# A change to a kernel

A Trainium2 kernel in raw Bass. Each change is traced through the code before it is run; then its result is given, and at the end why.

## The inputs

From the reference program:

~~~python
kernel_name = 'mk_gnn_preln_d1_gnn_r64_586c95'
~~~

The reference program's inputs, by name, type and shape:

~~~text
x: float32 [100000, 160]
src: int32 [25000]
dst: int32 [25000]
edge_attr_3: float32 [25000, 3]
edge_attr_64: float32 [25000, 64]
L0_gnn_W_skip0: float32 [64, 96]
L0_gnn_W_skip1: float32 [32, 32]
L0_gnn_W_nl0: float32 [64, 64]
L0_gnn_W_nl1: float32 [32, 32]
L0_gnn_W_fc1: float32 [64, 64]
L0_gnn_W_fc2: float32 [64, 224]
L0_gnn_W_out_s: float32 [96, 96]
L0_gnn_W_out_v: float32 [128, 32]
~~~

## The kernel

This version passes the check below. Parts that the changes do not touch are left out, as marked.

~~~python
from contextlib import ExitStack
import concourse.bass as bass
from concourse import mybir
ALU = mybir.AluOpType
ACT = mybir.ActivationFunctionType
F32 = mybir.dt.float32
F16 = mybir.dt.float16
BF16 = mybir.dt.bfloat16
I32 = mybir.dt.int32
AX_X = mybir.AxisListType.X
P = 128
EPS = 1e-5
def gnn_layer(nc, x, src, dst, edge_vec, edge_feat_t, w_skip0, w_skip1, w_nl0, w_nl1,
              w_fc1, w_fc2, w_out_s, w_out_v, out):
    N, F = x.shape
    S = w_skip0.shape[0]
    V = w_skip1.shape[0]
    SG = w_skip0.shape[1]
    W = w_fc2.shape[1]
    Z = SG + 3 * V
    assert (S, V, F, SG, W) == (64, 32, 160, 96, 224)
    ET, NT = src.shape
    GE = 4
    NG = NT // GE
    EF = w_fc1.shape[0]
    assert NT % GE == 0 and NT % 8 == 0
    G = 8
    MN = P * G
    NM = -(-N // MN)
    LAST_P = (N - (NM - 1) * MN) // G
    assert N % G == 0
    BPM = G // 2
    NB = NM * BPM
    CAP = P
    MW = 200
    LOCAL, NODE = Z, Z + 1
    TP = 2 * P + 3 * V
    TS = 256
    messages = nc.dram_tensor("messages", (1 + ET * NT, MW), F32).ap()
    with ExitStack() as ctx:
        def sb(name, shape, dt=F32):
            return ctx.enter_context(nc.sbuf_tensor(name, shape, dt))
        def sem(name):
            return ctx.enter_context(nc.semaphore(name))
# ... lines 45 to 73 left out
        most = sb("most", [ET, 1])
        most_i = sb("most_i", [ET, 1], I32)
        wsk_a = sb("wsk_a", [P, SG + 2 * V])
        wsk_z = sb("wsk_z", [P, 4 * V])
        wnl_a = sb("wnl_a", [P, S + 2 * V])
        wnl_z = sb("wnl_z", [P, 4 * V])
        wfc1 = sb("wfc1", [2 * EF, 2 * EF])
        wfc2 = sb("wfc2", [2 * EF, W])
        wo_a = sb("wo_a", [P, V + SG])
        wo_b = sb("wo_b", [P, SG + 3 * V])
        wo_c = sb("wo_c", [3 * V, 3 * V])
        BR = 8
        bin_hot = sb("bin_hot", [ET, BR, NB], BF16)
# ... lines 87 to 91 left out
        D = 4
# ... lines 93 to 96 left out
        U = 4
# ... lines 98 to 103 left out
        with ExitStack() as msg_ctx:
            def sb_msg(name, shape, dt=F32):
                return msg_ctx.enter_context(nc.sbuf_tensor(name, shape, dt))
# ... lines 107 to 118 left out
            tp = sb_msg("tp", [ET, 2, GE, 3 * P])
            xvh = sb_msg("xvh", [ET, GE, 3, V])
            dot = sb_msg("dot", [ET, 2, GE, V])
            w4xv = sb_msg("w4xv", [ET, GE, 3, V])
            cr_a = sb_msg("cr_a", [ET, GE, 3, V])
            cr_b = sb_msg("cr_b", [ET, GE, 3, V])
            tpt = sb_msg("tpt", [P, 2, 3 * ET])
        RC = 10
        NC = NT // RC
        CREDIT = 2 * RC
        again = sb("again", [ET, 2, RC, MW])
        rel = sb("rel", [ET, 2, RC])
        macro_base = sb("macro_base", [ET, 1])
        iota_key = sb("iota_key", [ET, MN])
        key_hot = sb("key_hot", [ET, 2, MN])
        slot_m = sb("slot_m", [P, U, BPM], I32)
        mg = sb("mg", [P, U, BPM, MW])
        hot = sb("hot", [P, 2, BPM, 2 * P])
        off = sb("off", [P, 2 * P])
        nt_a = sb("nt_a", [P, 2, 4 * P])
        nt_z = sb("nt_z", [P, 2, P])
        sg = sb("sg", [P, 2, 4, SG])
        ob = sb("ob", [P, U, G, F])
        s_in = sem("s_in")
        s_pad = sem("s_pad")
        s_w = sem("s_w")
        s_clr = sem("s_clr")
        s_const = sem("s_const")
        s_gp_steps = sem("s_gp_steps")
        s_dve_steps = sem("s_dve_steps")
        s_tab = sem("s_tab")
        s_sqrt = sem("s_sqrt")
        s_wready = sem("s_wready")
        s_row0 = sem("s_row0")
        s_held = sem("s_held")
        b_hot = sem("b_hot")
        b_pre = sem("b_pre")
        b_rank = sem("b_rank")
        b_off = sem("b_off")
        b_slot = sem("b_slot")
        b_row = sem("b_row")
        b_const = sem("b_const")
        b_tab = sem("b_tab")
# ... lines 162 to 190 left out
        e_m = sem("e_m")
        e_msb = sem("e_msb")
        e_st = [sem("e_st0"), sem("e_st1")]
        class Nodes:
            def __init__(self, name):
                self.x = [sem(f"{name}_x{u}") for u in range(U)]
                self.idx = sem(f"{name}_idx")
                self.g = [sem(f"{name}_g{u}") for u in range(U)]
                self.c = sem(f"{name}_c")
                self.var = sem(f"{name}_var")
                self.pw = sem(f"{name}_pw")
                self.ln = sem(f"{name}_ln")
                self.norm = sem(f"{name}_norm")
                self.norm_d = sem(f"{name}_norm_d")
                self.t = sem(f"{name}_t")
                self.ht = sem(f"{name}_ht")
                self.hot = sem(f"{name}_hot")
                self.off = sem(f"{name}_off")
                self.hot_a = sem(f"{name}_hot_a")
                self.z = sem(f"{name}_z")
                self.sg = sem(f"{name}_sg")
                self.mul = sem(f"{name}_mul")
                self.res = sem(f"{name}_res")
                self.st = [sem(f"{name}_st{u}") for u in range(U)]
        OPEN, ROUNDS = "open", "rounds"
        main = Nodes("n")
        redo = Nodes("r")
        r_iota = sem("r_iota")
        r_key = sem("r_key")
        r_m = [sem("r_m0"), sem("r_m1")]
        r_rel = sem("r_rel")
        r_base = sem("r_base")
        r_used = sem("r_used")
        weight_loads = [(wfc2[0:EF, :], w_fc2), (wfc2[EF:2 * EF, :], w_fc2)]
        for j in range(2):
            part = slice(EF * j, EF * j + EF)
            weight_loads.append((wfc1[part, part], w_fc1))
        weight_loads += [(wo_a[0:S, V:V + SG], w_out_s[0:S, :]), (wo_a[S:2 * S, 0:V], w_out_v[0:S, :]),
                         (wo_b[3 * V:4 * V, 0:SG], w_out_s[S:S + V, :]),
                         (wsk_a[0:S, 0:SG], w_skip0), (wnl_a[0:S, 0:S], w_nl0)]
        for j in range(3):
            part = slice(V * j, V * j + V)
            weight_loads += [(wo_b[part, SG + V * j:SG + V * j + V], w_out_v[S:S + V, :]),
                             (wo_c[part, part], w_out_v[S + V:S + 2 * V, :])]
        for j in range(2):
            rows = slice(S + V * j, S + V * j + V)
            weight_loads += [(wsk_a[rows, SG + V * j:SG + V * j + V], w_skip1),
                             (wnl_a[rows, S + V * j:S + V * j + V], w_nl1)]
        for j in range(4):
            cols = slice(V * j, V * j + V)
            weight_loads += [(wsk_z[j:P:4, cols], w_skip1), (wnl_z[j:P:4, cols], w_nl1)]
        def wait(eng, s, value):
            if not (isinstance(value, int) and value <= 0):
                eng.wait_ge(s, value)
        def earlier(q, b, depth, per):
            return q // depth * per if isinstance(q, int) else (q - b) * (per // depth)
        def edge_tiles(eng, body):
            def round_b(q):
                for k in range(BR):
                    body(q * BR + k, k)
            round_b(0)
            with eng.Fori(1, NT // BR - 1) as q:
                round_b(q)
            round_b(NT // BR - 1)
        def tile_exists(t):
            return not isinstance(t, int) or 0 <= t < NT
        def groups(eng, body):
            loops = (NG - 3 - D) // D
            for q in range(D):
                body(q, q % D)
            with eng.Fori(0, loops) as r:
                for b in range(D):
                    body(D * r + (D + b), b)
            for q in range(D * (loops + 1), NG + 3):
                body(q, q % D)
        def within(q):
            return not isinstance(q, int) or 0 <= q < NG
        def chunks(eng, body):
            with eng.Fori(0, NC // 2) as r:
                body(2 * r, 0)
                body(2 * r + 1, 1)
        def macros(eng, body):
            full = (NM - 4 - U) // U
            for i in range(U):
                body(i, i % U)
            with eng.Fori(0, full) as r:
                for u in range(U):
                    body(U * r + (U + u), u)
            for i in range(U + U * full, NM):
                body(i, i % U)
        def macro_exists(i):
            return not isinstance(i, int) or 0 <= i < NM
        with ExitStack() as psum_ctx:
            def ps(name, shape, dt=F32):
                return psum_ctx.enter_context(nc.psum_tensor(name, shape, dt))
# ... lines 286 to 299 left out
            q_tz = [bank[1][:, 0:P], bank[1][:, 512:512 + P]]
            q_z = [bank[2 + h][:, :].rearrange("p (t c) -> p t c", c=TS) for h in range(2)]
            block = psum_ctx.enter_context(nc.Block())
            @block.sync
            def _(sp):
# ... lines 305 to 312 left out
                def store_msgs(p, b):
                    sp.wait_ge(e_fix, p + 1)
                    rows = messages[bass.ds(p * (GE * ET) + 1, GE * ET), :]
                    sp.dma_start(rows.rearrange("(t p) c -> p t c", p=ET), msg[:, b, :, V:V + MW]).then_inc(e_st[b], 16)
                def load_f(q, c):
                    wait(sp, e_h1, q - 1)
                    sp.dma_start(ef[:, c, :], edge_feat_t[bass.ds(q * (2 * EF), 2 * EF), :]).then_inc(e_f[c], 16)
                load_f(0, 0)
                def round_e(q, b):
                    if within(q + 1):
                        load_f(q + 1, 1 - b % 2)
                    if within(q - 3):
                        store_msgs(q - 3, 1 - b % 2)
                def nodes(n, every, parts=(OPEN, ROUNDS)):
                    def load_x(i, u):
                        rows = x[bass.ds(i * MN, MN), :].rearrange("(p g) f -> p g f", g=G)
                        sp.dma_start(xb[:, u, :, :], rows).then_inc(n.x[u], 16)
                    def load_last(u):
                        rows = x[(NM - 1) * MN:N, :].rearrange("(p g) f -> p g f", g=G)
                        sp.dma_start(xb[0:LAST_P, u, :, :], rows).then_inc(n.x[u], 16)
                    def store_o(i, u):
                        sp.wait_ge(n.res, i + 1)
                        if isinstance(i, int) and i == NM - 1:
                            rows = out[(NM - 1) * MN:N, :].rearrange("(p g) f -> p g f", g=G)
                            sp.dma_start(rows, ob[0:LAST_P, u, :, :]).then_inc(n.st[u], 16)
                        else:
                            rows = out[bass.ds(i * MN, MN), :].rearrange("(p g) f -> p g f", g=G)
                            sp.dma_start(rows, ob[:, u, :, :]).then_inc(n.st[u], 16)
                    if OPEN in parts:
                        load_x(0, 0)
                        load_x(1, 1)
                        load_x(2, 2)
                    if ROUNDS not in parts:
                        return
                    def round_n(i, u):
                        if macro_exists(i - 1):
                            store_o(i - 1, (u + 3) % U)
                        if isinstance(i, int) and i + 3 == NM - 1:
                            load_last((u + 3) % U)
                        elif macro_exists(i + 3):
                            load_x(i + 3, (u + 3) % U)
                        if every:
                            def chunk(k, b):
                                sp.wait_ge(r_used, RC * (i * NC + k - 1) + CREDIT)
                                rows = messages[bass.ds(k * (RC * ET) + 1, RC * ET), :]
                                sp.dma_start(again[:, b, :, :], rows.rearrange("(t p) c -> p t c", p=ET)
                                             ).then_inc(r_m[b], 16)
                            chunks(sp, chunk)
                    macros(sp, round_n)
                    store_o(NM - 1, (NM - 1) % U)
                    for u in range(U):
                        sp.wait_ge(n.st[u], 16 * len(range(u, NM, U)))
                nodes(main, False, (OPEN,))
                groups(sp, round_e)
# ... lines 367 to 371 left out
            def _(pool):
# ... lines 373 to 386 left out
                def rows_of(q, b):
                    wait(pool, e_x[b], earlier(q, b, D, 64))
                    pool.tensor_copy(dst_g[:, b, :], dst_i[:, bass.ds(q * GE, GE)]).then_inc(e_idx, 1)
                def gathers(q, b):
                    wait(pool, e_norm, q - D + 1)
                    pool.wait_ge(e_idx, q + 1)
                    pool.sem_inc(s_held, 1)
                    for t in range(GE):
                        pool.indirect_dma_start(xg[:, b, t, :], None, x[:, :],
                                                bass.IndirectOffsetOnAxis(ap=dst_g[:, b, t:t + 1], axis=0)
                                                ).then_inc(e_x[b], 16)
                def scales(q, b):
                    pool.wait_ge(e_var, q + 1)
                    pool.tensor_tensor(e_rstd[:, b, :], e_sum[:, b, 4, :], neg_half[0:ET, 0:GE], ALU.pow).then_inc(e_pw, 1)
# ... lines 401 to 405 left out
                def tile_b(t, k):
                    wait(pool, b_tab, t - GE + 1)
                    pool.wait_ge(b_rank, t + 1)
                    pool.sem_inc(s_held, 1)
                    pool.tensor_scalar(slot_r[:, k % GE, :], iota_slot[0:ET, :], rank[:, k:k + 1], row_no[:, 0:1],
                                       ALU.is_equal, ALU.mult).then_inc(b_row, 1)
# ... lines 412 to 416 left out
                def round_e(q, b):
# ... lines 418 to 423 left out
                    if within(q - 1):
# ... lines 425 to 430 left out
                        pool.tensor_tensor(cr_a[:, :, 2, :], w4xv[:, :, 0, :],
                                           h[:, :, 1:2].to_broadcast((ET, GE, V)), ALU.mult).then_inc(e_gp, 1)
                    if isinstance(q, int) and q == NG:
                        nodes(main, False, (OPEN,))
                def nodes(n, every, parts=(OPEN, ROUNDS)):
                    def rows_of(i, u):
                        wait(pool, n.g[u], earlier(i, u, U, 64))
                        pool.tensor_copy(slot_m[:, u, :], slots_i[:, bass.ds(i * BPM, BPM)]).then_inc(n.idx, 1)
                    def fetch(i, u):
                        wait(pool, n.z, 2 * (i - U) + 2)
                        pool.wait_ge(n.idx, i + 1)
                        pool.sem_inc(s_held, 1)
                        for k in range(BPM):
                            pool.indirect_dma_start(mg[:, u, k, :], None, messages[:, :],
                                                    bass.IndirectOffsetOnAxis(ap=slot_m[:, u, k:k + 1], axis=0)
                                                    ).then_inc(n.g[u], 16)
                    def ln_n(i, u):
                        pool.wait_ge(n.var, i + 1)
                        pool.tensor_tensor(n_rstd[:, u, :], n_sum[:, u, 4, :], neg_half[:, :], ALU.pow).then_inc(n.pw, 1)
                    if OPEN in parts:
                        ln_n(0, 0)
                        ln_n(1, 1)
                    if ROUNDS not in parts:
                        return
                    if not every:
                        for i in range(U):
                            rows_of(i, i)
                        fetch(0, 0)
                        fetch(1, 1)
                    def round_n(i, u):
                        if macro_exists(i + 2):
                            if not every:
                                fetch(i + 2, (u + 2) % U)
                            ln_n(i + 2, (u + 2) % U)
                        if macro_exists(i + 4) and not every:
                            rows_of(i + 4, u)
                    macros(pool, round_n)
# ... lines 468 to 478 left out
            def _(dve):
                steps = [0]
                def link(ins):
                    steps[0] += 1
                    ins.then_inc(s_dve_steps, 1)
                    dve.wait_ge(s_dve_steps, steps[0])
                for t in (wfc1, wo_a, wo_b, wo_c, wsk_a, wsk_z, wnl_a, wnl_z, row0, zeros_w):
                    dve.memset(t[:], 0.0)
                dve.memset(msg[:, :, :, V + NODE + 1:V + MW], 0.0)
# ... lines 488 to 495 left out
                link(dve.tensor_tensor(vec_sq[:], vec[:], vec[:], ALU.mult))
                link(dve.tensor_tensor(vec_d2[:], vec_sq[:, :, 0], vec_sq[:, :, 1], ALU.add))
                dve.tensor_tensor(vec_d2[:], vec_d2[:], vec_sq[:, :, 2], ALU.add).then_inc(s_tab, 1)
                dve.tensor_copy(iota_bin[:], iota_i[:, 0:NB])
                dve.tensor_copy(iota_slot[:], iota_i[:, 0:CAP])
                dve.tensor_copy(iota_local[:], iota_i[:, 0:2 * P])
                link(dve.tensor_scalar(tmp_a[:], src_i[:], 10, 2, ALU.logical_shift_right, ALU.logical_shift_left))
                link(dve.tensor_scalar(tmp_b[:], src_i[:], 1, BPM - 1, ALU.logical_shift_right, ALU.bitwise_and))
                link(dve.tensor_tensor(bin_of[:], tmp_a[:], tmp_b[:], ALU.add))
                link(dve.tensor_scalar(tmp_a[:], src_i[:], 3, P - 1, ALU.logical_shift_right, ALU.bitwise_and))
                link(dve.tensor_scalar(tmp_b[:], src_i[:], 1, 7, ALU.bitwise_and, ALU.logical_shift_left))
                link(dve.tensor_tensor(place_of[:, :, 0], tmp_a[:], tmp_b[:], ALU.add))
                dve.tensor_copy(place_of[:, :, 1], src_i[:])
                dve.tensor_copy(tile_no[:], iota_i[0:ET, 0:NT])
                link(dve.tensor_copy(row_no[:], row_i[:]))
                def layer_norm(rows, stat, sums, chain, base, done, meanwhile=(None, None)):
                    for t in range(rows.shape[1]):
                        last = dve.bn_stats(stat[:, t, :], rows[:, t, :])
                    last.then_inc(chain, 1)
                    dve.wait_ge(chain, base + 1)
                    dve.tensor_tensor(sums[:, 0, :], stat[:, :, 1], stat[:, :, 4], ALU.subtract)
                    dve.tensor_tensor(sums[:, 1, :], stat[:, :, 2], stat[:, :, 5], ALU.add)
                    dve.tensor_tensor(sums[:, 2, :], stat[:, :, 1], stat[:, :, 4], ALU.add).then_inc(chain, 1)
                    if meanwhile[0]:
                        meanwhile[0]()
                    dve.wait_ge(chain, base + 2)
                    dve.tensor_tensor(sums[:, 3, :], sums[:, 0, :], sums[:, 0, :], ALU.mult)
                    dve.tensor_scalar(sums[:, 1, :], sums[:, 1, :], 1.0 / F, EPS, ALU.mult, ALU.add).then_inc(chain, 1)
                    if meanwhile[1]:
                        meanwhile[1]()
                    dve.wait_ge(chain, base + 3)
                    dve.scalar_tensor_tensor(out=sums[:, 4, :], in0=sums[:, 3, :], scalar=0.25,
                                             in1=sums[:, 1, :], op0=ALU.mult, op1=ALU.add).then_inc(done, 1)
                def shift(bias, sums, rstd):
                    return dve.scalar_tensor_tensor(out=bias, in0=sums[:, 2, :], scalar=-0.5, in1=rstd,
                                                    op0=ALU.mult, op1=ALU.mult)
                def shift_e(q, b):
                    dve.wait_ge(e_pw, q + 1)
                    shift(e_bias[:, b, :], e_sum[:, b, :, :], e_rstd[:, b, :]).then_inc(e_ln, 1)
                def stats_e(q, b):
                    dve.wait_ge(e_x[b], earlier(q, b, D, 64) + 64)
                    wait(dve, e_norm, q - D + 1)
                    layer_norm(xg[0:ET, b, :, :], e_stat[:, b, :, :], e_sum[:, b, :, :], e_sums, 3 * q, e_var)
                dve.memset(most[:], 0.0)
                dve.tensor_scalar(neg_tile[:], tile_no[:], -1.0, None, ALU.mult).then_inc(b_const, 1)
                def bins_of(t, k):
                    wait(dve, b_tab, t - BR + 1)
                    dve.tensor_scalar(bin_hot[:, k, :], iota_bin[0:ET, :], bin_of[:, bass.ds(t, 1)], None,
                                      ALU.is_equal).then_inc(b_hot, 1)
                for t in range(4):
# ... lines 546 to 549 left out
                def tile_b(t, k):
                    wait(dve, b_rank, t - 1)
                    dve.wait_ge(b_pre, t + 1)
                    dve.tensor_tensor_reduce(out=rank_junk[:, k % 2, :], in0=bin_hot[:, k, :], in1=p_cnt[k % 2], scale=1.0,
                                             scalar=0.0, op0=ALU.mult, op1=ALU.add,
                                             accum_out=rank[:, k:k + 1]).then_inc(b_rank, 1)
                    if tile_exists(t + 4):
                        bins_of(t + 4, (k + 4) % BR)
# ... lines 558 to 563 left out
                dve.scalar_tensor_tensor(out=slots_i[:], in0=p_tile, scalar=float(ET), in1=tab_row[:],
                                         op0=ALU.mult, op1=ALU.add).then_inc(b_fin, 1)
                def products(p, c):
                    w = w_sb[:, c, :, :]
                    h3 = hat[:, bass.ds(p * GE, GE), 0:3].unsqueeze(3)
                    h = hat[:, bass.ds(p * GE, GE), :]
                    dve.wait_ge(e_wsb, p + 1)
# ... lines 571 to 573 left out
                    wait(dve, e_tt, GE * (p - 1))
                    dve.tensor_tensor(w4xv[:], w[:, :, W - V:W].unsqueeze(2).to_broadcast((ET, GE, 3, V)),
                                      p_xv, ALU.mult).then_inc(e_w4xv, 1)
                    dve.tensor_tensor(xvh[:], h3.to_broadcast((ET, GE, 3, V)), p_xv, ALU.mult).then_inc(e_dot, 1)
                    dve.tensor_tensor(tp[:, c, :, 0:2 * S].rearrange("p t (j k) -> p t j k", j=2),
                                      w[:, :, 0:2 * S].rearrange("p t (j k) -> p t j k", j=2),
                                      p_xs.unsqueeze(2).to_broadcast((ET, GE, 2, S)), ALU.mult)
                    dve.tensor_tensor(tp[:, c, :, P:P + 3 * V].rearrange("p t (i k) -> p t i k", i=3),
                                      w[:, :, 2 * S:2 * S + V].unsqueeze(2).to_broadcast((ET, GE, 3, V)),
                                      p_xv, ALU.mult).then_inc(e_px, 1)
                    dve.wait_ge(e_dot, 3 * p + 1)
                    dve.tensor_tensor(dot[:, 0, :, :], xvh[:, :, 0, :], xvh[:, :, 1, :], ALU.add).then_inc(e_dot, 1)
                    dve.wait_ge(e_w4xv, p + 1)
                    dve.tensor_tensor(cr_b[:, :, 0, :], w4xv[:, :, 2, :], h[:, :, 1:2].to_broadcast((ET, GE, V)), ALU.mult)
                    dve.wait_ge(e_dot, 3 * p + 2)
                    dve.tensor_tensor(dot[:, 1, :, :], dot[:, 0, :, :], xvh[:, :, 2, :], ALU.add).then_inc(e_dot, 1)
                    dve.tensor_tensor(cr_b[:, :, 1:3, :], w4xv[:, :, 0:2, :],
                                      h[:, :, 2:4].unsqueeze(3).to_broadcast((ET, GE, 2, V)), ALU.mult).then_inc(e_cross, 1)
                    dve.wait_ge(e_dot, 3 * p + 3)
                    dve.tensor_tensor(tp[:, c, :, P + 3 * V:2 * P], dot[:, 1, :, :],
# ... lines 594 to 598 left out
                def complete(p, c):
                    h3 = hat[:, bass.ds(p * GE, GE), 0:3].unsqueeze(3).to_broadcast((ET, GE, 3, V))
                    v = msg[:, c, :, V + SG:V + Z].rearrange("p t (i k) -> p t i k", i=3)
                    dve.wait_ge(e_msb, 2 * p + 2)
                    wait(dve, e_fix, p)
                    dve.tensor_tensor(hu[:], msg[:, c, :, 0:V].unsqueeze(2).to_broadcast((ET, GE, 3, V)), h3,
                                      ALU.mult).then_inc(e_hu, 1)
                    dve.tensor_copy(msg[:, c, :, V + LOCAL:V + NODE + 1], place_of[:, bass.ds(p * GE, GE), :])
                    dve.wait_ge(e_hu, p + 1)
                    dve.tensor_tensor(v, v, hu[:], ALU.add).then_inc(e_fix, 1)
                def round_e(q, b):
                    if within(q + 1):
                        shift_e(q + 1, (b + 1) % D)
                    if within(q + 2):
                        stats_e(q + 2, (b + 2) % D)
                    if within(q - 3):
                        complete(q - 3, (b + 1) % 2)
                    if within(q - 1):
                        products(q - 1, (b + 1) % 2)
                    if isinstance(q, int) and q == NG:
                        nodes(main, False, (OPEN,))
                def nodes(n, every, parts=(OPEN, ROUNDS)):
                    def stats_n(i, u, meanwhile=(None, None)):
                        dve.wait_ge(n.x[u], earlier(i, u, U, 16) + 16)
                        wait(dve, n.norm, 2 * (i - U) + 2)
                        wait(dve, n.norm_d, 2 * (i - U) + 2)
                        layer_norm(xb[:, u, :, :], n_stat[:, u, :, :], n_sum[:, u, :, :], n.c, 3 * i, n.var,
                                   meanwhile)
                    def hot_n(i, u, bins=range(BPM - 1)):
                        if 0 in bins:
                            dve.wait_ge(n.g[u], earlier(i, u, U, 64) + 64)
                            wait(dve, n.z, 2 * (i - 2) + 2)
                        for k in bins:
                            last = dve.tensor_scalar(hot[:, u % 2, k, :], iota_local[:], mg[:, u, k, LOCAL:LOCAL + 1],
                                                     None, ALU.is_equal)
                        if BPM - 2 in bins:
                            last.then_inc(n.hot, 1)
                    def gate(i, u, h):
                        if h == 0:
                            wait(dve, n.st[u], earlier(i, u, U, 16))
                        dve.wait_ge(n.sg, 2 * i + h + 1)
                        z = q_z[h]
                        o = ob[:, u, 4 * h:4 * h + 4, :]
                        dve.tensor_tensor(o[:, :, 0:S], z[:, :, 0:S], sg[:, h, :, 0:S], ALU.mult)
                        dve.tensor_tensor(o[:, :, S:F].rearrange("p t (i k) -> p t i k", i=3),
                                          z[:, :, SG:Z].rearrange("p t (i k) -> p t i k", i=3),
                                          sg[:, h, :, S:SG].unsqueeze(2).to_broadcast((P, 4, 3, V)),
                                          ALU.mult).then_inc(n.mul, 1)
                    def residual(i, u):
                        dve.wait_ge(n.mul, 2 * i + 2)
                        dve.tensor_tensor(ob[:, u, :, :], ob[:, u, :, :], xb[:, u, :, :], ALU.add).then_inc(n.res, 1)
                    def places(i):
                        def chunk(k, b):
                            c = i * NC + k
                            dve.wait_ge(r_m[b], (c + (2 if b == 0 else 1)) // 2 * 16 if isinstance(c, int)
                                        else (c + (2 if b == 0 else 1)) * 8)
                            dve.tensor_scalar(rel[:, b, :], again[:, b, :, NODE], macro_base[:, :], None,
                                              ALU.subtract).then_inc(r_rel, 1)
                            dve.wait_ge(r_rel, c + 1)
                            for t in range(RC):
                                m = c * RC + t
                                dve.wait_ge(r_used, m - 1 + CREDIT)
                                dve.tensor_scalar(key_hot[:, t % 2, :], iota_key[:], rel[:, b, t:t + 1], None,
                                                  ALU.is_equal).then_inc(n.hot, 1)
                        chunks(dve, chunk)
                        dve.tensor_scalar(macro_base[:], macro_base[:], float(MN), None, ALU.add).then_inc(r_base, 1)
                        dve.wait_ge(r_base, i + 1)
                    def shift_n(i, u):
                        dve.wait_ge(n.pw, i + 1)
                        shift(n_bias[:, u, :], n_sum[:, u, :, :], n_rstd[:, u, :]).then_inc(n.ln, 1)
                    def norm_last(i, u):
                        wait(dve, n.t, 2 * (i - 2) + 2)
                        dve.wait_ge(n.ln, i + 1)
                        for g in (3, 7):
                            dve.tensor_scalar(nn[:, u % 2, g // 4, :, 3], xb[:, u, g, :], n_rstd[:, u, g:g + 1],
                                              n_bias[:, u, g:g + 1], ALU.mult, ALU.add).then_inc(n.norm_d, 1)
                    if OPEN in parts:
                        stats_n(0, 0)
# ... lines 677 to 683 left out
                    def round_n(i, u):
                        if macro_exists(i - 1):
                            gate(i - 1, (u + 3) % U, 1)
                        if macro_exists(i + 1):
                            shift_n(i + 1, (u + 1) % U)
                            norm_last(i + 1, (u + 1) % U)
                        if macro_exists(i - 1):
                            residual(i - 1, (u + 3) % U)
                        if macro_exists(i + 1) and not every:
                            hots = [lambda b=b: hot_n(i + 1, (u + 1) % U, b) for b in (range(0, 2), range(2, BPM - 1))]
                        else:
                            hots = [None, None]
                        if macro_exists(i + 2):
                            stats_n(i + 2, (u + 2) % U, hots)
                        else:
                            for h in hots:
                                if h:
                                    h()
                        if every:
                            places(i)
                        gate(i, u, 0)
                    macros(dve, round_n)
                    gate(NM - 1, (NM - 1) % U, 1)
                    residual(NM - 1, (NM - 1) % U)
                dve.wait_ge(s_sqrt, 1)
                link(dve.reciprocal(vec_r[:], vec_r[:]))
                link(dve.tensor_tensor(vec_n[:, 0, :], vec_r[:], vec_d2[:], ALU.mult))
                link(dve.tensor_tensor(vec_n[:, 1, :], vec_n[:, 0, :], vec_r[:], ALU.mult))
                link(dve.tensor_scalar(vec_n[:, 0, :], vec_n[:, 1, :], -0.5, 1.5, ALU.mult, ALU.add))
                link(dve.tensor_tensor(vec_r[:], vec_r[:], vec_n[:, 0, :], ALU.mult))
                link(dve.tensor_tensor(hat[:, :, 0:3], vec[:], vec_r[:, :].unsqueeze(2).to_broadcast((ET, NT, 3)), ALU.mult))
                dve.tensor_copy(hat[:, :, 3], hat[:, :, 0]).then_inc(s_tab, 1)
                dve.wait_ge(s_tab, 2)
                dve.wait_ge(s_w, 16 * len(weight_loads))
                dve.tensor_scalar(wo_a[0:S, :], wo_a[0:S, :], 1.0 / 32.0, None, ALU.mult)
                dve.tensor_scalar(wo_a[S:2 * S, :], wo_a[S:2 * S, :], 3.0 ** 0.5 / 32.0, None, ALU.mult)
                dve.tensor_scalar(wo_b[:], wo_b[:], 1.0 / 32.0, None, ALU.mult)
                dve.tensor_scalar(wo_c[:], wo_c[:], 1.5 ** 0.5 / 32.0, None, ALU.mult).then_inc(s_wready, 1)
                groups(dve, round_e)
                nodes(main, False, (ROUNDS,))
                dve.wait_ge(b_fin, 1)
                with dve.If(dve.value_load(most_i[0:1, 0:1]) > CAP):
                    dve.wait_ge(r_iota, 1)
                    for g in range(2):
                        dve.tensor_scalar(iota_key[:, 512 * g:512 * g + 512], iota_i[0:ET, :], float(4 * g), None, ALU.add)
                    dve.memset(macro_base[:], 0.0).then_inc(r_key, 1)
                    dve.wait_ge(r_key, 1)
                    nodes(redo, True)
            @block.scalar
            def _(act):
                act.wait_ge(s_tab, 1)
                act.activation(vec_r[:], vec_d2[:], ACT.Sqrt).then_inc(s_sqrt, 1)
                def norm_e(q, b, tiles):
                    act.wait_ge(e_ln, q + 1)
                    wait(act, e_t, q - 1)
                    for t in tiles:
                        last = act.activation(hn[:, b % 2, :, t], xg[0:ET, b, t, :], ACT.Relu,
                                              bias=e_bias[:, b, t:t + 1], scale=e_rstd[:, b, t:t + 1])
                    if GE - 1 in tiles:
                        last.then_inc(e_norm, 1)
                norm_e(0, 0, range(GE))
                act.wait_ge(b_const, 1)
                def slots_of(t, k):
                    act.activation(slot_t[:, k % GE, :], off_slot[:, k % GE, :], ACT.Relu,
                                   bias=tile_no[:, bass.ds(t, 1)], scale=neg_tile[:, bass.ds(t, 1)]).then_inc(b_slot, 1)
                def tile_b(t, k):
                    wait(act, b_tab, t - GE + 1)
                    wait(act, b_off, t)
                    act.wait_ge(b_rank, t + 1)
                    act.activation(off_slot[:, k % GE, :], iota_slot[0:ET, :], ACT.Abs, bias=rank[:, k:k + 1],
                                   scale=-1.0).then_inc(b_off, 1)
                    if tile_exists(t - 1):
                        slots_of(t - 1, (k - 1) % BR)
# ... lines 757 to 761 left out
                def round_e(q, b):
                    c = b % 2
                    def take(t):
                        p = q - 2
                        if within(p):
                            act.wait_ge(e_tt, GE * p + t + 1)
                            wait(act, e_m, GE * p + t - 1)
                            act.activation(tpt[:, t % 2, :], p_tt, ACT.Copy).then_inc(e_ttsb, 1)
                    def put(p, c, j):
                        if within(p):
                            act.wait_ge(e_m, GE * p + 2 * j + 2)
                            if j == 0:
                                wait(act, e_st[c], earlier(p, c, 2, 16))
                            act.activation(msg[:, c, 2 * j:2 * j + 2, 0:V + Z], p_m, ACT.Copy).then_inc(e_msb, 1)
                    if within(q):
# ... lines 777 to 800 left out
                def nodes(n, every, parts=(OPEN, ROUNDS)):
                    def norm(i, u, h):
                        act.wait_ge(n.ln, i + 1)
                        wait(act, n.t, 2 * (i - 2) + h + 1)
                        for g in range(4 * h, 4 * h + 3):
                            last = act.activation(nn[:, u % 2, h, :, g % 4], xb[:, u, g, :], ACT.Relu,
                                                  bias=n_bias[:, u, g:g + 1], scale=n_rstd[:, u, g:g + 1])
                        last.then_inc(n.norm, 1)
                    def evacuate(i, h):
                        act.wait_ge(n.t, 2 * i + h + 1)
                        wait(act, n.z, 2 * i + h - 1)
                        act.activation(nt_a[:, h, :], q_t[h], ACT.Relu)
                        act.activation(nt_z[:, h, :], q_tz[h], ACT.Relu).then_inc(n.ht, 1)
                    def distances(i, u):
                        act.wait_ge(n.g[u], earlier(i, u, U, 64) + 64)
                        wait(act, n.hot_a, i)
                        act.activation(off[:], iota_local[:], ACT.Abs, bias=mg[:, u, BPM - 1, LOCAL:LOCAL + 1],
                                       scale=-1.0).then_inc(n.off, 1)
                    def last_hot(i, u):
                        wait(act, n.z, 2 * (i - 2) + 2)
                        act.wait_ge(n.off, i + 1)
                        act.activation(hot[:, u % 2, BPM - 1, :], off[:], ACT.Relu, bias=ones[:, 0:1],
                                       scale=-1.0).then_inc(n.hot_a, 1)
                    def sigmoids(i, h):
                        act.wait_ge(n.z, 2 * i + h + 1)
                        wait(act, n.mul, 2 * i + h - 1)
                        act.activation(sg[:, h, :, :], q_z[h][:, :, 0:SG], ACT.Sigmoid).then_inc(n.sg, 1)
                    if OPEN in parts:
                        norm(0, 0, 0)
                        norm(0, 0, 1)
                    if ROUNDS not in parts:
                        return
                    evacuate(0, 0)
                    if not every:
                        distances(0, 0)
                        last_hot(0, 0)
                    def round_n(i, u):
                        if macro_exists(i - 1):
                            sigmoids(i - 1, 1)
                        evacuate(i, 1)
                        if macro_exists(i + 1):
                            norm(i + 1, (u + 1) % U, 0)
                            if not every:
                                distances(i + 1, (u + 1) % U)
                        sigmoids(i, 0)
                        if macro_exists(i + 1):
                            if not every:
                                last_hot(i + 1, (u + 1) % U)
                            evacuate(i + 1, 0)
                            norm(i + 1, (u + 1) % U, 1)
                    macros(act, round_n)
                    sigmoids(NM - 1, 1)
                groups(act, round_e)
                nodes(main, False, (ROUNDS,))
                act.wait_ge(b_fin, 1)
                with act.If(act.value_load(most_i[0:1, 0:1]) > CAP):
                    nodes(redo, True)
            @block.tensor
            def _(pe):
                pe.wait_ge(b_hot, 1)
                for o in (p_cnt[0], p_cnt[1], p_tile, p_row):
                    pe.matmul(o, zeros_bf[0:ET, 0:o.shape[0]], zeros_bf[0:ET, :], start=True, stop=False,
                              skip_group_check=True)
                def count(k, tri, of):
                    return pe.matmul(p_cnt[k % 2], tri[:], bin_hot[:, of % BR, :], start=False, stop=False,
                                     skip_group_check=True)
                def table(t, k):
                    pe.wait_ge(b_slot, t + 1)
                    pe.wait_ge(b_row, t + 1)
                    for o, slot in ((p_tile, slot_t), (p_row, slot_r)):
                        last = pe.matmul(o, slot[:, k % GE, :], bin_hot[:, k, :], start=False, stop=False,
                                         skip_group_check=True)
                    last.then_inc(b_tab, 1)
# ... lines 874 to 877 left out
                def tile_b(t, k):
                    if tile_exists(t + 2):
                        pe.wait_ge(b_hot, t + 3)
                    pe.wait_ge(b_rank, t + 1)
                    count(k, tri_rest, k)
                    if tile_exists(t + 2):
                        count(k, ones_bf, k + 1)
                        count(k, tri_before, k + 2).then_inc(b_pre, 1)
                    if tile_exists(t - 2):
                        table(t - 2, (k - 2) % BR)
# ... lines 888 to 897 left out
                def turn_rows(q, c):
                    pe.wait_ge(e_norm, q + 1)
                    wait(pe, e_ht, q)
                    wait(pe, e_hid, q)
                    for t in range(GE):
                        pe.transpose(p_t[:, t * ET:(t + 1) * ET], hn[:, c, 0:P, t], idt)
                    pe.transpose(p_tz, hn[:, c, P:F, :], idt).then_inc(e_t, 1)
                turn_rows(0, 0)
                def round_e(q, b):
                    p, c = q - 2, b % 2
                    def turn(t, p=p, c=c):
                        if not within(p):
                            return
                        if t == 0:
                            pe.wait_ge(e_tp, p + 1)
                        wait(pe, e_ttsb, GE * p + t)
                        for i in range(3):
                            last = pe.transpose(p_tt[:, i * ET:(i + 1) * ET], tp[:, c, t, i * P:i * P + P], idt)
                        last.then_inc(e_tt, 1)
                    def project(t):
# ... lines 918 to 920 left out
                        if isinstance(p, int) and p + t == 0:
                            pe.wait_ge(s_wready, 1)
                        if t % 2 == 0:
                            wait(pe, e_msb, 2 * p + t // 2)
                        a = tpt[:, t % 2, :]
                        pe.matmul(p_m[:, t % 2, 0:V + SG], a[:, 0:ET], wo_a[:], start=(t % 2 == 0), stop=True,
                                  skip_group_check=True)
                        pe.matmul(p_m[:, t % 2, V:V + Z], a[:, ET:2 * ET], wo_b[:], start=False, stop=True,
                                  skip_group_check=True)
                        last = pe.matmul(p_m[:, t % 2, V + SG:V + Z], a[0:3 * V, 2 * ET:3 * ET], wo_c[:],
                                         start=False, stop=True, skip_group_check=True)
                        last.then_inc(e_m, 1)
                    def weights(tiles):
                        if not within(q):
                            return
                        if 0 in tiles:
                            pe.wait_ge(e_hid, q + 1)
                            wait(pe, e_wsb, q)
                        for t in tiles:
                            part = slice(EF * (t // 2), EF * (t // 2) + EF)
                            last = pe.matmul(p_w[:, t, :], hid[part, t % 2 * ET:(t % 2 + 1) * ET], wfc2[part, :],
                                             start=True, stop=True)
                        if GE - 1 in tiles:
                            last.then_inc(e_w, 1)
                    if within(q):
                        pe.wait_ge(e_f[c], earlier(q, c, 2, 16) + 16)
                        pe.wait_ge(e_ht, q + 1)
                        pe.matmul(p_h, wfc1[:], ef[:, c, :], start=True, stop=True).then_inc(e_h1, 1)
# ... lines 949 to 964 left out
                                      start=(t % 2 == 0), stop=True, skip_group_check=True)
                            if t % 2 == 1:
                                j = t // 2
                                last = pe.matmul(p_x[:, 2 * j:2 * j + 2, P:F], hz[:, c, :],
                                                 wnl_z[:, 2 * V * j:2 * V * j + 2 * V],
                                                 start=False, stop=True, skip_group_check=True)
                        last.then_inc(e_xs, 1)
                groups(pe, round_e)
                pe.wait_ge(e_msb, 2 * NG)
                def nodes(n, every):
                    def turn(i, u, h):
                        pe.wait_ge(n.norm, 2 * i + h + 1)
                        pe.wait_ge(n.norm_d, 2 * i + h + 1)
                        wait(pe, n.ht, 2 * i + h - 1)
                        for t in range(4):
                            pe.transpose(q_t[h][:, t * P:(t + 1) * P], nn[:, u % 2, h, 0:P, t], ident[:])
                        pe.transpose(q_tz[h], nn[:, u % 2, h, P:F, :], ident[:]).then_inc(n.t, 1)
                    def skip(i, h):
                        z = q_z[h]
                        pe.wait_ge(n.ht, 2 * i + h + 1)
                        wait(pe, n.mul, 2 * i + h - 1)
                        for t in range(4):
                            pe.matmul(z[:, t, 0:F], nt_a[:, h, t * P:(t + 1) * P], wsk_a[:], start=(t % 2 == 0),
                                      stop=False, skip_group_check=True)
                            if t % 2 == 1:
                                j = t // 2
                                pe.matmul(z[:, 2 * j:2 * j + 2, F:Z], nt_z[:, h, :],
                                          wsk_z[:, 2 * V * j:2 * V * j + 2 * V],
                                          start=False, stop=every, skip_group_check=True)
                    def add(i, u, h):
                        if h == 0:
                            pe.wait_ge(n.hot, i + 1)
                        else:
                            pe.wait_ge(n.hot_a, i + 1)
                        for t in range(4):
                            g = 4 * h + t
                            last = pe.matmul(q_z[h][:, t, 0:Z], hot[:, u % 2, g // 2, (g % 2) * P:(g % 2) * P + P],
                                             mg[:, u, g // 2, 0:Z], start=False, stop=True, skip_group_check=True)
                        last.then_inc(n.z, 1)
                    def add_every(i):
                        def chunk(k, b):
                            for t in range(RC):
                                pe.wait_ge(n.hot, (i * NC + k) * RC + t + 1)
                                for g in range(G):
                                    last = pe.matmul(q_z[g // 4][:, g % 4, 0:Z], key_hot[:, t % 2, g * P:g * P + P],
                                                     again[:, b, t, 0:Z], start=False, stop=True, skip_group_check=True)
                                last.then_inc(r_used, 1)
                        chunks(pe, chunk)
                        for h in range(2):
                            pe.matmul(q_z[h][:, 0, 0:Z], zeros_w[:], again[:, 0, 0, 0:Z], start=False, stop=True,
                                      skip_group_check=True).then_inc(n.z, 1)
                    turn(0, 0, 0)
                    def round_n(i, u):
                        turn(i, u, 1)
                        skip(i, 0)
                        if not every:
                            add(i, u, 0)
                        if macro_exists(i + 1):
                            turn(i + 1, (u + 1) % U, 0)
                        skip(i, 1)
                        if every:
                            add_every(i)
                        else:
                            add(i, u, 1)
                    macros(pe, round_n)
                nodes(main, False)
# ... lines 1031 to 1034 left out
_WEIGHTS = ["W_skip0", "W_skip1", "W_nl0", "W_nl1", "W_fc1", "W_fc2", "W_out_s", "W_out_v"]
def _swap(a, rows, cols):
    import numpy as _np
    n = a.shape[0]
    v = a[:, 64:].reshape(n, rows, cols).transpose(0, 2, 1).reshape(n, rows * cols)
    return _np.ascontiguousarray(_np.concatenate([a[:, :64], v], axis=1))
# ... lines 1041 to 1055 left out
def kernel(**inputs):
    import concourse.bacc as _bacc
    from concourse import mybir as _mybir
    from concourse.bass_utils import run_bass_kernel_spmd as _run
    arrays = layout(inputs)
    nc = _bacc.Bacc("TRN2", target_bir_lowering=False, num_devices=1)
    args = [nc.dram_tensor(n, a.shape, _mybir.dt.from_np(a.dtype), kind="ExternalInput").ap()
            for n, a in arrays.items()]
    out = nc.dram_tensor("out_0_dram", arrays["x"].shape, _mybir.dt.float32, kind="ExternalOutput").ap()
    gnn_layer(nc, *args, out)
    r = _run(nc, [arrays], core_ids=[0])
    return _swap(r.results[0]["out_0_dram"], 3, 32)
~~~

## The check

Each version is built for the chip and then run in the instruction-level simulator with its race detector on. The run must end, and the outputs must be finite and agree with the reference within bounds. A version can fail by a data race, a semaphore race, a deadlock, NaN or inf, wrong values, a read of memory that it has not written, or a refusal by the build. The simulator fills memory that was never written with NaN and refuses most reads of bytes that still belong to an earlier tile. The race detector takes semaphore waits and drains, with what follows from them, as order. Queue order serves between TensorE's matmuls and transposes, except in the row-tile case below; on another engine it does not order a compute instruction's write after an earlier compute instruction's read, whatever the distance. It also counts as data races, when nothing orders them, two engines on one PSUM bank and 32-partition quadrant, reads included; two matmuls from different row tiles of one tiling mode into one bank and quadrant; and two Pool instructions in which different Q7 cores both read or both write the same 16 partitions, the cores being counted from each operand's start partition. A wait on an engine's compute instruction covers its earlier compute instructions. Most reads of SBUF or PSUM bytes last written under another tensor's name are refused, padding included.

## Change 1, to the kernel above

~~~diff
--- before.py
+++ after.py
@@ -137,7 +137,7 @@
         off = sb("off", [P, 2 * P])
         nt_a = sb("nt_a", [P, 2, 4 * P])
         nt_z = sb("nt_z", [P, 2, P])
-        sg = sb("sg", [P, 2, 4, SG])
+        sg = sb("sg", [P, 2, 4, V])
         ob = sb("ob", [P, U, G, F])
         s_in = sem("s_in")
         s_pad = sem("s_pad")
@@ -209,6 +209,8 @@
                 self.hot_a = sem(f"{name}_hot_a")
                 self.z = sem(f"{name}_z")
                 self.sg = sem(f"{name}_sg")
+                self.fs = sem(f"{name}_fs")
+                self.one = sem(f"{name}_one")
                 self.mul = sem(f"{name}_mul")
                 self.res = sem(f"{name}_res")
                 self.st = [sem(f"{name}_st{u}") for u in range(U)]
@@ -639,10 +641,12 @@
                         dve.wait_ge(n.sg, 2 * i + h + 1)
                         z = q_z[h]
                         o = ob[:, u, 4 * h:4 * h + 4, :]
-                        dve.tensor_tensor(o[:, :, 0:S], z[:, :, 0:S], sg[:, h, :, 0:S], ALU.mult)
+                        dve.tensor_scalar(sg[:, h, :, :], sg[:, h, :, :], 1.0, None, ALU.add).then_inc(n.one, 1)
+                        dve.wait_ge(n.fs, 2 * i + h + 1)
+                        dve.wait_ge(n.one, 2 * i + h + 1)
                         dve.tensor_tensor(o[:, :, S:F].rearrange("p t (i k) -> p t i k", i=3),
                                           z[:, :, SG:Z].rearrange("p t (i k) -> p t i k", i=3),
-                                          sg[:, h, :, S:SG].unsqueeze(2).to_broadcast((P, 4, 3, V)),
+                                          sg[:, h, :, :].unsqueeze(2).to_broadcast((P, 4, 3, V)),
                                           ALU.mult).then_inc(n.mul, 1)
                     def residual(i, u):
                         dve.wait_ge(n.mul, 2 * i + 2)
@@ -716,9 +720,12 @@
                 dve.wait_ge(s_tab, 2)
                 dve.wait_ge(s_w, 16 * len(weight_loads))
                 dve.tensor_scalar(wo_a[0:S, :], wo_a[0:S, :], 1.0 / 32.0, None, ALU.mult)
-                dve.tensor_scalar(wo_a[S:2 * S, :], wo_a[S:2 * S, :], 3.0 ** 0.5 / 32.0, None, ALU.mult)
-                dve.tensor_scalar(wo_b[:], wo_b[:], 1.0 / 32.0, None, ALU.mult)
-                dve.tensor_scalar(wo_c[:], wo_c[:], 1.5 ** 0.5 / 32.0, None, ALU.mult).then_inc(s_wready, 1)
+                dve.tensor_scalar(wo_a[S:2 * S, :], wo_a[S:2 * S, :], 3.0 ** 0.5 / 64.0, None, ALU.mult)
+                dve.tensor_scalar(wo_b[:, 0:SG], wo_b[:, 0:SG], 1.0 / 32.0, None, ALU.mult)
+                dve.tensor_scalar(wo_b[:, SG:Z], wo_b[:, SG:Z], 1.0 / 64.0, None, ALU.mult)
+                dve.tensor_scalar(wsk_a[:, SG:F], wsk_a[:, SG:F], 0.5, None, ALU.mult)
+                dve.tensor_scalar(wsk_z[:], wsk_z[:], 0.5, None, ALU.mult)
+                dve.tensor_scalar(wo_c[:], wo_c[:], 1.5 ** 0.5 / 64.0, None, ALU.mult).then_inc(s_wready, 1)
                 groups(dve, round_e)
                 nodes(main, False, (ROUNDS,))
                 dve.wait_ge(b_fin, 1)
@@ -821,10 +828,13 @@
                         act.wait_ge(n.off, i + 1)
                         act.activation(hot[:, u % 2, BPM - 1, :], off[:], ACT.Relu, bias=ones[:, 0:1],
                                        scale=-1.0).then_inc(n.hot_a, 1)
-                    def sigmoids(i, h):
+                    def gates(i, u, h):
+                        if h == 0:
+                            wait(act, n.st[u], earlier(i, u, U, 16))
                         act.wait_ge(n.z, 2 * i + h + 1)
                         wait(act, n.mul, 2 * i + h - 1)
-                        act.activation(sg[:, h, :, :], q_z[h][:, :, 0:SG], ACT.Sigmoid).then_inc(n.sg, 1)
+                        act.activation(sg[:, h, :, :], q_z[h][:, :, S:SG], ACT.Tanh, scale=0.5).then_inc(n.sg, 1)
+                        act.activation(ob[:, u, 4 * h:4 * h + 4, 0:S], q_z[h][:, :, 0:S], ACT.Silu).then_inc(n.fs, 1)
                     if OPEN in parts:
                         norm(0, 0, 0)
                         norm(0, 0, 1)
@@ -836,20 +846,20 @@
                         last_hot(0, 0)
                     def round_n(i, u):
                         if macro_exists(i - 1):
-                            sigmoids(i - 1, 1)
+                            gates(i - 1, (u + 3) % U, 1)
                         evacuate(i, 1)
                         if macro_exists(i + 1):
                             norm(i + 1, (u + 1) % U, 0)
                             if not every:
                                 distances(i + 1, (u + 1) % U)
-                        sigmoids(i, 0)
+                        gates(i, u, 0)
                         if macro_exists(i + 1):
                             if not every:
                                 last_hot(i + 1, (u + 1) % U)
                             evacuate(i + 1, 0)
                             norm(i + 1, (u + 1) % U, 1)
                     macros(act, round_n)
-                    sigmoids(NM - 1, 1)
+                    gates(NM - 1, (NM - 1) % U, 1)
                 groups(act, round_e)
                 nodes(main, False, (ROUNDS,))
                 act.wait_ge(b_fin, 1)
~~~

### Trace

1. Hunks in order.
 a. `sg` shrinks from [P,2,4,SG] to [P,2,4,V].
 b. `Nodes` gains semaphores `fs` and `one`.
 c. `gate` on Vector drops the scalar product, adds 1.0 to `sg` in place (inc `n.one`), waits `n.fs` and `n.one`, then multiplies the vector columns.
 d. Weight scaling: `wo_a[S:2S]`, `wo_b[:, SG:Z]` and `wo_c` are halved, and `wsk_a[:, SG:F]` and `wsk_z` get factor 0.5.
 e. `sigmoids` becomes `gates(i, u, h)`: a wait on `n.st[u]`, Tanh of `q_z[h][:, :, S:SG]` with scale 0.5 into `sg`, and Silu of `q_z[h][:, :, 0:S]` straight into `ob`.
 f. The three call sites pass `u`.

2. Shapes. S=64, SG=96, V=32, so S:SG is 32 wide and matches `sg[:, h, :, :]` = [P,4,32]. The Silu goes from [P,4,64] at PSUM stride 256 to [P,4,64] at `ob` stride 160. The broadcast `unsqueeze(2)` gives (P,4,3,32), equal to `z[:, :, SG:Z]`, which is 96 wide. SBUF shrinks. `Nodes` holds 28 semaphores plus 2, twice over, so 4 are added. The full total includes left-out lines, but the printed ones are below the 256 on the core, of which some are reserved.

3. Is the algebra the same? 1+tanh(z/2) equals 2·sigmoid(z), so the vector columns of z must be exactly half. There are five sources.
 - `wo_a[S:2S, 0:V]` feeds `msg[..0:V]`, which `complete` multiplies into `hu` and adds to V+SG:V+Z. It is halved. Rows S:2S hold nothing at V:V+SG (memset zero), so no scalar column is touched.
 - `wo_b` rows 0:3V fill columns SG:SG+3V = 96:192 = SG:Z. These are halved, and `0:SG` keeps 1/32.
 - `wo_c` feeds only V+SG:V+Z and is halved.
 - `wsk_a` has width SG+2V = 160 = F. `w_skip1` sits at SG+V·j for j=0,1, which is SG:F, and is halved.
 - `wsk_z` feeds only F:Z and is halved.
 The scalar and gate columns 0:SG stay whole, and `residual` adds the unscaled `xb` afterwards. The scalar output z·sigmoid(z) is Silu(z). For very negative z the sum 1+tanh cancels to an absolute error near 1e-7, which is small in the product.

4. Are the new weight scalings ordered? The loads of `wsk_a` and `wsk_z` are in `weight_loads`, and Vector waits `s_w >= 16 * len(weight_loads)`. The scalings come before the `wo_c` instruction that increments `s_wready`. PE waits `s_wready` at p+t==0, and that wait covers the earlier Vector instructions. `skip`, the printed reader of `wsk_*`, runs after `groups`. The regions scaled are disjoint from each other. The zeros come from memsets at the start of Vector's stream. The `s_clr` lines are left out, but every scaled tensor already had its zeros loaded over under that scheme. Closed.

5. PSUM: can Activation and Vector be on bank pair `q_z[h]` together? `n.sg` is now raised by Tanh while Silu still has to read the same banks. After `dve.wait_ge(n.sg, 2 * i + h + 1)` Vector touches only `sg` in SBUF. Its first read of z follows `dve.wait_ge(n.fs, 2 * i + h + 1)`, which Silu raises. For (0,0) that is fs≥1, for (0,1) fs≥2, for (5,1) fs≥12, and for the last 2·NM. Activation issues gates in the order (0,0),(0,1),(1,0), so the counts match. PE's overwrite in `skip` waits `n.mul` at 2i+h-1, the multiply of (i-1,h), which itself came after fs. Silu is therefore covered too.

6. `sg` hazards. The in-place add reads what Tanh wrote, and `n.sg` orders that. The product reads the add's result. The Trainium skill (Vector engine) says the DRAIN does not make a same-engine read-after-write safe without a semaphore, and here `wait_ge(n.one, 2i+h+1)` stands between them. `n.one` gets one increment per gate, in gate order (i,0),(i,1). Tanh of (i,h) overwrites after `wait(act, n.mul, 2 * i + h - 1)`: for (1,0) that is mul≥1, the reader of (0,0); for (1,1) it is mul≥2. Vector's next add in that half follows through `n.sg`, so its write-after-read is ordered as well.

7. `ob` has a new writer on Activation. Could Silu write slot u while the store of i-4 reads it? At h==0 Activation waits `n.st[u]`. For i=0..3 the value is 0. In the loop i=4r+4+u gives (i-u)·4 = 16r+16, so r=0 asks for 16, the first store of the slot. The tail uses i//4·16. h==1 follows on the same queue after that wait. Store i waits `n.res`, which depends on this gate, so no later increment can meet the wait early. The store of i-4 waited on its `res`, so old `residual` accesses are covered too. Slot numbers: the call for i-1 uses (u+3)%U, at u=0 slot 3, the slot Vector's `gate` uses. The final call uses (NM-1)%U.

8. `residual` reads and writes all 160 columns. Columns 0:64 of both halves come from Silu with fs 2i+1 and 2i+2, both waited by Vector in `gate` before it. Columns 64:160 come from mul≥2i+2. No byte is left unwritten, and Vector's write of columns S:F is disjoint from Silu's write.

9. Main to redo: redo's semaphores start at zero, so its first gates wait on neither stores nor mul. Could Silu hit `ob` before main's last stores finish? Activation waits redo `n.z >= 1`, raised after `add_every`, whose matmuls wait `n.hot`. Vector raises that after `r_m`, from DMAs the sync queue issues only after waiting all main `n.st[u]` at 16·len(range). The chain is complete. The same `n.hot` follows all of main's Vector reads of `sg`. The PE redo entry is left out (lines 1031 to 1034), but main's Silu precedes main's mul through fs, so whatever covered the old reads covers this one.

10. Deadlock: Activation at round i needs the store of i-4, issued by sync in round i-3 after `residual(i-4)`, which Vector runs in its round i-3. That needs only gates(i-4,·,1) from Activation's round i-3. Vector's new wait on `n.fs` needs Silu, which directly follows Tanh with no wait between. In redo, sync stores before its chunks, so the same lag holds. No cycle.

11. Operands: Activation may read PSUM and write SBUF. Tanh, Silu and an immediate scale are legal by the Trainium skill (ScalarE), which lists both functions. Table loads are placed by the build, and a set change costs time only. Vector's product has one PSUM input. `nodes` and `round_e` are partly left out, but every printed call of `sigmoids` is renamed.

12. The riskiest new access is Silu's read of `q_z[h]` after `n.sg` has been raised, closed by `dve.wait_ge(n.fs, 2 * i + h + 1)`. Next is Silu's write into `ob`, closed by Activation's wait on `n.st[u]`. The halving is consistent across all five vector sources. What remains is builder or simulator support for Silu. The forecast is a pass.

Verdict before the run: it passes the check (chance of passing: 87 in 100).

### Result

The version passed the check. It also gave the right result on a Trainium2 chip.

## Why change 1 passed

A near version was refused by the build:

~~~text
AssertionError: scalar_tensor_tensor: in0 lowers to [[256, 128], [32, 4], [0, 3], [1, 32]], which has 3 free dimensions of more than one element; the compiler back end takes at most two besides the partition dimension (contiguous dimensions merge: slice or rearrange the operand so that they do, or issue one scalar_tensor_tensor per outer index) (the compiler back end: "ScalarTensorTensor instruction requires 2D or 3D inputs")
  line 707, in nodes: macros(dve, round_n)
  line 276, in macros: body(i, i % U)
  line 706, in round_n: gate(i, u, 0)
  line 643, in gate: dve.scalar_tensor_tensor(out=o[:, :, S:F].rearrange("p t (i k) -> p t i k", i=3),
~~~

From that version to this one:

~~~diff
--- before.py
+++ after.py
@@ -211,4 +211,5 @@
                 self.sg = sem(f"{name}_sg")
                 self.fs = sem(f"{name}_fs")
+                self.one = sem(f"{name}_one")
                 self.mul = sem(f"{name}_mul")
                 self.res = sem(f"{name}_res")
@@ -641,12 +642,13 @@
                         z = q_z[h]
                         o = ob[:, u, 4 * h:4 * h + 4, :]
-                        dve.scalar_tensor_tensor(out=o[:, :, S:F].rearrange("p t (i k) -> p t i k", i=3),
-                                                 in0=sg[:, h, :, :].unsqueeze(2).to_broadcast((P, 4, 3, V)),
-                                                 scalar=1.0,
-                                                 in1=z[:, :, SG:Z].rearrange("p t (i k) -> p t i k", i=3),
-                                                 op0=ALU.add, op1=ALU.mult).then_inc(n.mul, 1)
+                        dve.tensor_scalar(sg[:, h, :, :], sg[:, h, :, :], 1.0, None, ALU.add).then_inc(n.one, 1)
+                        dve.wait_ge(n.fs, 2 * i + h + 1)
+                        dve.wait_ge(n.one, 2 * i + h + 1)
+                        dve.tensor_tensor(o[:, :, S:F].rearrange("p t (i k) -> p t i k", i=3),
+                                          z[:, :, SG:Z].rearrange("p t (i k) -> p t i k", i=3),
+                                          sg[:, h, :, :].unsqueeze(2).to_broadcast((P, 4, 3, V)),
+                                          ALU.mult).then_inc(n.mul, 1)
                     def residual(i, u):
                         dve.wait_ge(n.mul, 2 * i + 2)
-                        dve.wait_ge(n.fs, 2 * i + 2)
                         dve.tensor_tensor(ob[:, u, :, :], ob[:, u, :, :], xb[:, u, :, :], ALU.add).then_inc(n.res, 1)
                     def places(i):
@@ -992,5 +994,4 @@
                         pe.wait_ge(n.ht, 2 * i + h + 1)
                         wait(pe, n.mul, 2 * i + h - 1)
-                        wait(pe, n.fs, 2 * i + h - 1)
                         for t in range(4):
                             pe.matmul(z[:, t, 0:F], nt_a[:, h, t * P:(t + 1) * P], wsk_a[:], start=(t % 2 == 0),
~~~

The deciding rule comes from the message: `scalar_tensor_tensor` takes at most two free dimensions of more than one element. The near version fused "add 1, multiply" into that instruction, with `in0=sg[:, h, :, :].unsqueeze(2).to_broadcast((P, 4, 3, V))`. It lowers to `[32, 4], [0, 3], [1, 32]`. The step of 0 cannot merge with a neighbour, so three free dimensions remain.

This version adds 1.0 with `tensor_scalar` over the plain [P, 4, V] slice. The broadcast stays in a `tensor_tensor`, the form in which the earlier kernel already read a (P, 4, 3, V) broadcast of `sg`, and this build accepts it.

The split creates a read of freshly written `sg` on the same engine. By the Trainium skill's Vector engine page, the DRAIN does not make that safe. `dve.wait_ge(n.one, 2 * i + h + 1)` does, with one increment per gate.

The other sensitive place is `n.sg`, which Tanh raises while Silu may still read `q_z[h]`. `dve.wait_ge(n.fs, 2 * i + h + 1)` stands before Vector's read of z. `n.mul` therefore follows Silu too, and it guards the matmuls that overwrite z and, through `residual`, the `ob` columns. What happens without either wait: not run.

The trace in hindsight. The forecast was right. 

Steps 5 to 7 decided it: `fs` 1, 2, 12 and 2·NM, `mul` 1 and 2 for the `sg` overwrite, and 16r+16 on `n.st[u]` all recount correctly. Step 3's halving covers all five vector sources.

Step 11 checked engine and memory legality but did not count free dimensions per operand, which is where the near version was refused; the build settles that for `tensor_tensor`.

Step 4 leaned on the left-out `s_clr` lines, and step 9 on PE's left-out redo entry. The result settles the doubt in step 12 about support for Silu, in the simulator and on a chip.

To carry over. When an add and a multiply over a broadcast operand are fused into `scalar_tensor_tensor` or split again, count each operand's unmerged free dimensions, a step of 0 included. If split, check for a semaphore wait between the in-place write and its same-engine read, and that the other engine's PSUM read has its own wait.
